# Pairing the Vector engine's straight-block sums over one contiguous product ring, with h0 and y_row turned into small rings

A Trainium2 kernel in raw Bass, reviewed for correctness before it was run.

## The reference

~~~python
import numpy as np
import jax
import jax.numpy as jnp
def _softmax(x, axis=-1):
    return jax.nn.softmax(x, axis=axis)
def _gelu(x):
    return jax.nn.gelu(x, approximate=True)
def _silu(x):
    return jax.nn.silu(x)
def _sigmoid(x):
    return jax.nn.sigmoid(x)
def _layernorm(x, axis=-1, eps=1e-05):
    m = jnp.mean(x, axis=axis, keepdims=True)
    v = jnp.var(x, axis=axis, keepdims=True)
    return (x - m) / jnp.sqrt(v + eps)
def _scatter_add(tgt, idx, src, axis=0):
    return tgt.at[idx].add(src)
def _segment_sum(src, seg, n):
    return jax.ops.segment_sum(src, seg, n)
kernel_name = 'mk_dlrm_tower_d1_rec_r8_303dd6'
def setup_inputs(seed: int=0):
    np.random.seed(seed)
    _w = jnp.asarray
    def _rec_inputs():
        import jax
        import jax.numpy as jnp
        _tk = jax.random.key(seed)
        dense_ctx = jax.random.normal(jax.random.fold_in(_tk, 190), (1024, 16), jnp.float32)
        ids = jnp.stack([jax.random.randint(jax.random.fold_in(_tk, 200 + f), (1024,), 0, v, jnp.int32) for f, v in enumerate([12500, 125000, 1000, 12500, 12500, 125000, 12500, 125000, 1000, 1000, 1000, 1000, 1250, 1000, 1250, 12500, 1250, 1000, 12500, 1250, 12500, 12500, 1250, 1000, 1250, 1250, 1000, 1000, 1000, 1000, 1000, 1000])], axis=1)
        tbl_0 = 0.05 * jax.random.normal(jax.random.fold_in(_tk, 500 + 0), (12500, 64), jnp.float32)
        tbl_1 = 0.05 * jax.random.normal(jax.random.fold_in(_tk, 500 + 1), (125000, 64), jnp.float32)
        tbl_2 = 0.05 * jax.random.normal(jax.random.fold_in(_tk, 500 + 2), (1000, 64), jnp.float32)
        tbl_3 = 0.05 * jax.random.normal(jax.random.fold_in(_tk, 500 + 3), (12500, 64), jnp.float32)
        tbl_4 = 0.05 * jax.random.normal(jax.random.fold_in(_tk, 500 + 4), (12500, 64), jnp.float32)
        tbl_5 = 0.05 * jax.random.normal(jax.random.fold_in(_tk, 500 + 5), (125000, 64), jnp.float32)
        tbl_6 = 0.05 * jax.random.normal(jax.random.fold_in(_tk, 500 + 6), (12500, 64), jnp.float32)
        tbl_7 = 0.05 * jax.random.normal(jax.random.fold_in(_tk, 500 + 7), (125000, 64), jnp.float32)
        tbl_8 = 0.05 * jax.random.normal(jax.random.fold_in(_tk, 500 + 8), (1000, 64), jnp.float32)
        tbl_9 = 0.05 * jax.random.normal(jax.random.fold_in(_tk, 500 + 9), (1000, 64), jnp.float32)
        tbl_10 = 0.05 * jax.random.normal(jax.random.fold_in(_tk, 500 + 10), (1000, 64), jnp.float32)
        tbl_11 = 0.05 * jax.random.normal(jax.random.fold_in(_tk, 500 + 11), (1000, 64), jnp.float32)
        tbl_12 = 0.05 * jax.random.normal(jax.random.fold_in(_tk, 500 + 12), (1250, 64), jnp.float32)
        tbl_13 = 0.05 * jax.random.normal(jax.random.fold_in(_tk, 500 + 13), (1000, 64), jnp.float32)
        tbl_14 = 0.05 * jax.random.normal(jax.random.fold_in(_tk, 500 + 14), (1250, 64), jnp.float32)
        tbl_15 = 0.05 * jax.random.normal(jax.random.fold_in(_tk, 500 + 15), (12500, 64), jnp.float32)
        tbl_16 = 0.05 * jax.random.normal(jax.random.fold_in(_tk, 500 + 16), (1250, 64), jnp.float32)
        tbl_17 = 0.05 * jax.random.normal(jax.random.fold_in(_tk, 500 + 17), (1000, 64), jnp.float32)
        tbl_18 = 0.05 * jax.random.normal(jax.random.fold_in(_tk, 500 + 18), (12500, 64), jnp.float32)
        tbl_19 = 0.05 * jax.random.normal(jax.random.fold_in(_tk, 500 + 19), (1250, 64), jnp.float32)
        tbl_20 = 0.05 * jax.random.normal(jax.random.fold_in(_tk, 500 + 20), (12500, 64), jnp.float32)
        tbl_21 = 0.05 * jax.random.normal(jax.random.fold_in(_tk, 500 + 21), (12500, 64), jnp.float32)
        tbl_22 = 0.05 * jax.random.normal(jax.random.fold_in(_tk, 500 + 22), (1250, 64), jnp.float32)
        tbl_23 = 0.05 * jax.random.normal(jax.random.fold_in(_tk, 500 + 23), (1000, 64), jnp.float32)
        tbl_24 = 0.05 * jax.random.normal(jax.random.fold_in(_tk, 500 + 24), (1250, 64), jnp.float32)
        tbl_25 = 0.05 * jax.random.normal(jax.random.fold_in(_tk, 500 + 25), (1250, 64), jnp.float32)
        tbl_26 = 0.05 * jax.random.normal(jax.random.fold_in(_tk, 500 + 26), (1000, 64), jnp.float32)
        tbl_27 = 0.05 * jax.random.normal(jax.random.fold_in(_tk, 500 + 27), (1000, 64), jnp.float32)
        tbl_28 = 0.05 * jax.random.normal(jax.random.fold_in(_tk, 500 + 28), (1000, 64), jnp.float32)
        tbl_29 = 0.05 * jax.random.normal(jax.random.fold_in(_tk, 500 + 29), (1000, 64), jnp.float32)
        tbl_30 = 0.05 * jax.random.normal(jax.random.fold_in(_tk, 500 + 30), (1000, 64), jnp.float32)
        tbl_31 = 0.05 * jax.random.normal(jax.random.fold_in(_tk, 500 + 31), (1000, 64), jnp.float32)
        _rk = jax.random.fold_in(_tk, 7)
        W_top1 = 0.0441942 * jax.random.normal(jax.random.fold_in(_tk, 801), (512, 512), jnp.float32)
        W_top2 = 0.0441942 * jax.random.normal(jax.random.fold_in(_tk, 802), (512, 256), jnp.float32)
        W_top3 = 0.0625 * jax.random.normal(jax.random.fold_in(_tk, 803), (256, 1), jnp.float32)
        b_top1 = jnp.zeros((512,), jnp.float32)
        b_top2 = jnp.zeros((256,), jnp.float32)
        return (dense_ctx, ids, tbl_0, tbl_1, tbl_2, tbl_3, tbl_4, tbl_5, tbl_6, tbl_7, tbl_8, tbl_9, tbl_10, tbl_11, tbl_12, tbl_13, tbl_14, tbl_15, tbl_16, tbl_17, tbl_18, tbl_19, tbl_20, tbl_21, tbl_22, tbl_23, tbl_24, tbl_25, tbl_26, tbl_27, tbl_28, tbl_29, tbl_30, tbl_31, W_top1, b_top1, W_top2, b_top2, W_top3)
    dense_ctx, ids, tbl_0, tbl_1, tbl_2, tbl_3, tbl_4, tbl_5, tbl_6, tbl_7, tbl_8, tbl_9, tbl_10, tbl_11, tbl_12, tbl_13, tbl_14, tbl_15, tbl_16, tbl_17, tbl_18, tbl_19, tbl_20, tbl_21, tbl_22, tbl_23, tbl_24, tbl_25, tbl_26, tbl_27, tbl_28, tbl_29, tbl_30, tbl_31, W_top1, b_top1, W_top2, b_top2, W_top3 = _rec_inputs()
    def _L0_rec_setup():
        import jax, jax.numpy as jnp
        import numpy as np
        B = 256
        NUM_FIELDS = 32
        EMBED = 64
        P = NUM_FIELDS * (NUM_FIELDS - 1) // 2
        _ROW, _COL = np.triu_indices(NUM_FIELDS, k=1)
        ROW_IDX = jnp.asarray(_ROW, dtype=jnp.int32)
        COL_IDX = jnp.asarray(_COL, dtype=jnp.int32)
        key = jax.random.key(seed)
        k1, k2 = jax.random.split(key)
        emb_inputs = jax.random.normal(k1, (B, NUM_FIELDS, EMBED), dtype=jnp.float32)
        fan_in = P * EMBED
        fan_out = EMBED
        std = float(np.sqrt(2.0 / (fan_in + fan_out)))
        kernel = jax.random.normal(k2, (EMBED, P, EMBED), dtype=jnp.float32) * std
        return {'emb_inputs': emb_inputs, 'kernel': kernel}
    _L0_rec_all = _L0_rec_setup()
    _L0_rec_in = {k: v for k, v in _L0_rec_all.items() if k in ('kernel',)}
    del _L0_rec_all
    return {'dense_ctx': dense_ctx, 'ids': ids, 'tbl_0': tbl_0, 'tbl_1': tbl_1, 'tbl_2': tbl_2, 'tbl_3': tbl_3, 'tbl_4': tbl_4, 'tbl_5': tbl_5, 'tbl_6': tbl_6, 'tbl_7': tbl_7, 'tbl_8': tbl_8, 'tbl_9': tbl_9, 'tbl_10': tbl_10, 'tbl_11': tbl_11, 'tbl_12': tbl_12, 'tbl_13': tbl_13, 'tbl_14': tbl_14, 'tbl_15': tbl_15, 'tbl_16': tbl_16, 'tbl_17': tbl_17, 'tbl_18': tbl_18, 'tbl_19': tbl_19, 'tbl_20': tbl_20, 'tbl_21': tbl_21, 'tbl_22': tbl_22, 'tbl_23': tbl_23, 'tbl_24': tbl_24, 'tbl_25': tbl_25, 'tbl_26': tbl_26, 'tbl_27': tbl_27, 'tbl_28': tbl_28, 'tbl_29': tbl_29, 'tbl_30': tbl_30, 'tbl_31': tbl_31, 'W_top1': W_top1, 'b_top1': b_top1, 'W_top2': W_top2, 'b_top2': b_top2, 'W_top3': W_top3, 'L0_rec_kernel': _L0_rec_in['kernel']}
def reference(dense_ctx, ids, tbl_0, tbl_1, tbl_2, tbl_3, tbl_4, tbl_5, tbl_6, tbl_7, tbl_8, tbl_9, tbl_10, tbl_11, tbl_12, tbl_13, tbl_14, tbl_15, tbl_16, tbl_17, tbl_18, tbl_19, tbl_20, tbl_21, tbl_22, tbl_23, tbl_24, tbl_25, tbl_26, tbl_27, tbl_28, tbl_29, tbl_30, tbl_31, W_top1, b_top1, W_top2, b_top2, W_top3, L0_rec_kernel):
    import jax
    import jax.numpy as jnp
    def _L0_rec_ref(emb_inputs, kernel):
        import jax, jax.numpy as jnp
        import numpy as np
        B = 256
        NUM_FIELDS = 32
        EMBED = 64
        P = NUM_FIELDS * (NUM_FIELDS - 1) // 2
        _ROW, _COL = np.triu_indices(NUM_FIELDS, k=1)
        ROW_IDX = jnp.asarray(_ROW, dtype=jnp.int32)
        COL_IDX = jnp.asarray(_COL, dtype=jnp.int32)
        p = emb_inputs[:, ROW_IDX]
        q = emb_inputs[:, COL_IDX]
        return jnp.einsum('bne,hne,bnh->bn', p, kernel, q)
    e = jnp.stack([tbl_0[ids[:, 0]], tbl_1[ids[:, 1]], tbl_2[ids[:, 2]], tbl_3[ids[:, 3]], tbl_4[ids[:, 4]], tbl_5[ids[:, 5]], tbl_6[ids[:, 6]], tbl_7[ids[:, 7]], tbl_8[ids[:, 8]], tbl_9[ids[:, 9]], tbl_10[ids[:, 10]], tbl_11[ids[:, 11]], tbl_12[ids[:, 12]], tbl_13[ids[:, 13]], tbl_14[ids[:, 14]], tbl_15[ids[:, 15]], tbl_16[ids[:, 16]], tbl_17[ids[:, 17]], tbl_18[ids[:, 18]], tbl_19[ids[:, 19]], tbl_20[ids[:, 20]], tbl_21[ids[:, 21]], tbl_22[ids[:, 22]], tbl_23[ids[:, 23]], tbl_24[ids[:, 24]], tbl_25[ids[:, 25]], tbl_26[ids[:, 26]], tbl_27[ids[:, 27]], tbl_28[ids[:, 28]], tbl_29[ids[:, 29]], tbl_30[ids[:, 30]], tbl_31[ids[:, 31]]], axis=1)
    z = _L0_rec_ref(e, L0_rec_kernel)
    z = z.reshape(z.shape[0], -1)
    h = jnp.concatenate([z, dense_ctx], axis=1)
    h = jnp.maximum(h @ W_top1 + b_top1, 0.0)
    h = jnp.maximum(h @ W_top2 + b_top2, 0.0)
    y = h @ W_top3
    return y
_drawn_inputs = setup_inputs
def setup_inputs(seed=0):
    import zlib
    import numpy as np
    out = dict(_drawn_inputs(seed))
    spreads = {'b_top1': (0.0, 0.1), 'b_top2': (0.0, 0.1)}
    factors = {'tbl_0': 8.0,
     'tbl_1': 8.0,
     'tbl_2': 8.0,
     'tbl_3': 8.0,
     'tbl_4': 8.0,
     'tbl_5': 8.0,
     'tbl_6': 8.0,
     'tbl_7': 8.0,
     'tbl_8': 8.0,
     'tbl_9': 8.0,
     'tbl_10': 8.0,
     'tbl_11': 8.0,
     'tbl_12': 8.0,
     'tbl_13': 8.0,
     'tbl_14': 8.0,
     'tbl_15': 8.0,
     'tbl_16': 8.0,
     'tbl_17': 8.0,
     'tbl_18': 8.0,
     'tbl_19': 8.0,
     'tbl_20': 8.0,
     'tbl_21': 8.0,
     'tbl_22': 8.0,
     'tbl_23': 8.0,
     'tbl_24': 8.0,
     'tbl_25': 8.0,
     'tbl_26': 8.0,
     'tbl_27': 8.0,
     'tbl_28': 8.0,
     'tbl_29': 8.0,
     'tbl_30': 8.0,
     'tbl_31': 8.0,
     'L0_rec_kernel': 8.0}
    for name, (base, spread) in spreads.items():
        noise = np.random.default_rng([zlib.crc32(name.encode()), seed]).standard_normal(out[name].shape)
        drawn = base * np.exp(spread * noise) if base else spread * noise
        out[name] = jnp.asarray(drawn.astype(out[name].dtype))
    for name, factor in factors.items():
        out[name] = (out[name] * factor).astype(out[name].dtype)
    return out
~~~

## The kernel before

This version passed the check below.

~~~python
from contextlib import ExitStack
from dataclasses import dataclass
import numpy as np
import concourse.bass as bass
from concourse import mybir
F32 = mybir.dt.float32
I32 = mybir.dt.int32
ALU = mybir.AluOpType
ACT = mybir.ActivationFunctionType
AX_X = mybir.AxisListType.X
P = 128
FIELDS = 32
EMBED = 64
BATCH = 1024
DENSE = 16
HID1, HID2 = 512, 256
TILES = BATCH // P
PAIRS = FIELDS * (FIELDS - 1) // 2
HALVES = 2
SLOTS = 8
BANK = SLOTS * EMBED
GROUPS = 4
GROUP = FIELDS // GROUPS
GROUP_PAIRS = GROUP // 2
@dataclass(frozen=True)
class Work:
    lower: tuple
    upper: tuple
    products: tuple
    slots: int = SLOTS
    def pieces(self):
        both = [(0, *p) for p in self.lower], [(1, *p) for p in self.upper]
        return [p for k in range(2) for side in both for p in side[k:k + 1]]
def full(m, c):
    return Work(((m, 0, SLOTS),), ((m, 0, SLOTS),), ((0, SLOTS, SLOTS * c, SLOTS * c),))
def own_first(g):
    m, f = GROUP_PAIRS * g, GROUP * g
    return Work(((m + 1, 0, 3), (m + 2, 3, 4)), ((m + 1, 0, 2), (m + 2, 2, 5)),
                ((0, 2, f, f), (2, 1, f + 3, f + 4), (3, 4, f, f)), 7)
def own_last(g):
    m, f = GROUP_PAIRS * g, GROUP * g
    return Work(((m, 0, 1), (m + 3, 1, 6)), ((m + 3, 0, 7),), ((0, 1, f + 1, f + 6), (1, 6, f, f)), 7)
def plan_blocks():
    def fulls(m):
        return [full(m, c) for c in range(m // GROUP_PAIRS)]
    blocks = [
        own_first(0), own_last(0), *fulls(4), *fulls(5), *fulls(6), own_first(1), *fulls(7), own_last(1),
        *fulls(8), *fulls(9), *fulls(10), own_first(2), *fulls(11), own_last(2),
        *fulls(12), *fulls(13), *fulls(14), own_first(3), *fulls(15)[:2], own_last(3), *fulls(15)[2:]]
    order = "SSSTTSSSTSSTTTST" "TSTSSSTTTSTSTTST"
    plan = list(zip(blocks, [kind == "T" for kind in order], strict=True))
    assert all(len(b.products) == 1 for b, turned in plan if turned)
    return plan
PLAN = plan_blocks()
BLOCKS = [b for b, _ in PLAN]
TURNED = [t for _, t in PLAN]
NB = len(BLOCKS)
NT = sum(TURNED)
NS = NB - NT
K_AT = [EMBED * sum(b.slots for b in BLOCKS[:n]) for n in range(NB + 1)]
T_INDEX = [sum(TURNED[:n]) for n in range(NB)]
S_INDEX = [n - T_INDEX[n] for n in range(NB)]
TURNED_AT = [n for n in range(NB) if TURNED[n]]
FIRST_PARTS = [(0, 4), (4, 6), (6, 8), (8, 10), (10, 12), (12, 14), (14, 16)]
SECOND_PARTS = [(0, 4), (4, 8), (8, 12), (12, 16)]
PARTS = [(0, 8), (8, 12), (12, 16)]
def parts_of(t):
    return (FIRST_PARTS, SECOND_PARTS)[t] if t < 2 else PARTS
def part_of(parts, n):
    return next(p for p, (_, stop) in enumerate(parts) if max(piece[0] for piece in BLOCKS[n].lower) < stop)
LOW = SLOTS // 2
ON_DVE = 4
USLOTS = 3
SRING = 5
TRING = 13
EMBS = 2
GATHER_AT = [
    ("u", 9), ("u", 10), ("u", 12), ("mlp", 2), ("u", 13), ("u", 14), ("u", 15), ("u", 17), ("u", 18), ("mlp", 3),
    ("u", 19), ("u", 21), ("u", 22), ("pick", 0), ("pick", 3), ("u", 24), ("u", 26), ("pick", 4), ("pick", 7),
    ("u", 28), ("u", 29), ("u", 31), ("pick", 10)]
OWN_GATHER_AT = [
    ("u", 0), ("u", 1), ("u", 3), ("pick", 15), ("u", 4), ("u", 5), ("u", 6), ("u", 8), ("mlp", 0)]
FIRST_GATHERS = {10: ("turn", 0), 12: ("u", 0), 14: ("u", 1), 16: ("turn", 1), 18: ("u", 2), 20: ("u", 3),
                 21: ("turn", 2), 22: ("u", 4), 23: ("u", 5), 24: ("u", 6), 25: ("turn", 3), 26: ("u", 7),
                 27: ("u", 8), 28: ("u", 9), 29: ("turn", 4), 30: ("u", 10), 31: ("u", 11)}
SECOND_GATHERS = [
    ("u", 12), ("u", 13), ("u", 14), ("u", 15), ("turn", 5), ("u", 16), ("u", 17), ("u", 18), ("u", 19), ("u", 20),
    ("turn", 6), ("u", 21), ("u", 22), ("u", 24), ("u", 25), ("pick", 1), ("u", 26), ("u", 27), ("pick", 5),
    ("u", 28), ("u", 29), ("u", 30), ("u", 31)]
assert len(GATHER_AT) + len(OWN_GATHER_AT) == FIELDS and len(SECOND_GATHERS) == len(GATHER_AT)
def gather_step(t, f):
    early = f < len(GATHER_AT)
    tile, step = (t - 1, GATHER_AT[f]) if early else (t, OWN_GATHER_AT[f - len(GATHER_AT)])
    return tile, step
def places(n):
    b = BLOCKS[n]
    found = []
    for half, side in enumerate((b.lower, b.upper)):
        with_k = {at + d: 2 * m + half for m, at, w in side for d in range(w)}
        other = {p[0] + d: p[2 + half] + d for p in b.products for d in range(p[1])}
        found += [(half * SLOTS + s, with_k[s], other[s]) for s in range(b.slots)]
    return found
def act_slots(n):
    return [s for s, _, _ in places(n)][:HALVES * BLOCKS[n].slots - ON_DVE]
ACT_COLUMN = [sum(len(act_slots(k)) for k in range(n) if not TURNED[k]) for n in range(NB)]
ON_ACT = sum(len(act_slots(n)) for n in range(NB) if not TURNED[n])
STRAIGHT = ON_ACT + NS * ON_DVE
S_CHUNKS = (STRAIGHT + DENSE) // P
T_CHUNKS = NT * HALVES * SLOTS // P
LAST_STRAIGHT = max(n for n in range(NB) if not TURNED[n])
LAST_ON_ACT = BLOCKS[LAST_STRAIGHT].slots
LAST_SHARED = ACT_COLUMN[LAST_STRAIGHT] + LAST_ON_ACT
CHUNKS = S_CHUNKS + T_CHUNKS
QUAD = 32
PICK = T_CHUNKS * P
assert (STRAIGHT + DENSE) % P == 0 and (NT * HALVES * SLOTS) % P == 0 and CHUNKS == 4
def sum_place(b, half, d):
    return d % T_CHUNKS, QUAD * (half * HALVES + d // T_CHUNKS), b
def pair_row(i, j):
    i, j = min(i, j), max(i, j)
    return i * (2 * FIELDS - i - 1) // 2 + j - i - 1
def w1_rows():
    rows = [None] * (T_CHUNKS * P)
    for n in range(NB):
        if TURNED[n]:
            for s, j, i in places(n):
                chunk, quad, place = sum_place(T_INDEX[n], s // SLOTS, s % SLOTS // 2)
                rows[chunk * P + quad + 2 * place + s % 2] = pair_row(i, j)
    straight = [n for n in range(NB) if not TURNED[n]]
    rows += [pair_row(i, j) for n in straight for s, i, j in places(n) if s in act_slots(n)]
    rows += [pair_row(i, j) for n in straight for s, i, j in places(n) if s not in act_slots(n)]
    return rows + list(range(PAIRS, PAIRS + DENSE))
K_PER_LOAD = 2
K_WITH_PART = [4, 6, 8, 10, 12, 14, 16]
FIRST_TURN_AT = {0: 0, 2: 1, 4: 2, 7: 3, 10: 4, 16: 5, 21: 6}
EARLY_TURN_AT = 27
FIRST_EARLY_TURN_AT = 28
SECOND_TURN_AT = {0: 1, 5: 2, 12: 3}
TURN_AT = {3: 1, 12: 2}
def own_turns(t):
    return SECOND_TURN_AT if t == 1 else TURN_AT
def early_turn(t, n):
    return t + 1 < TILES and n == (EARLY_TURN_AT if t else FIRST_EARLY_TURN_AT)
def slot_uses():
    uses = []
    for t in range(TILES):
        for n in range(NB):
            if t == 0 and n in FIRST_TURN_AT:
                uses.append(("turn", 0, FIRST_TURN_AT[n]))
            uses.append(("u", t, n))
            if t > 0 and n in own_turns(t):
                uses.append(("turn", t, own_turns(t)[n]))
            if early_turn(t, n):
                uses.append(("turn", t + 1, 0))
    return uses
SLOT_USE = {use: at for at, use in enumerate(slot_uses())}
def used(t, n):
    return SLOT_USE["u", t, n] + 1
def turned(t, n):
    return SLOT_USE["turn", t, part_of(parts_of(t), n)] + 1
assert all(turned(t, n) < used(t, n) for t in range(TILES) for n in range(NB))
PORTION = NT // 4
LATE_SPREAD_AT, HIDDEN1_AT, LATE_HIDDEN1_AT, HIDDEN2_AT, SUMS_AT, LATE_SUMS_AT, SPREAD_AT = 3, 8, 12, 18, 23, 27, 31
LAST_SPREAD_AT = 29
PICKS_AT = [SUMS_AT, LATE_SUMS_AT, SPREAD_AT, LATE_SPREAD_AT]
MLP_STEPS_AT = [HIDDEN1_AT, HIDDEN1_AT, LATE_HIDDEN1_AT, HIDDEN2_AT]
STEPS = 3
LOGIT = CHUNKS - 1
def build(nc, ids, tables, k_pairs, dense, w1, b1, w2, b2, w3, ident, pick, out):
    with ExitStack() as ctx:
        def sb(name, shape, dt=F32):
            return ctx.enter_context(nc.sbuf_tensor(name, shape, dt))
        def sem(name):
            return ctx.enter_context(nc.semaphore(name))
        k_sb = sb("k_sb", [P, K_AT[NB]])
        emb = [sb(f"emb{u}", [P, FIELDS * EMBED]) for u in range(EMBS)]
        emb_t = [sb(f"emb_t{u}", [P, FIELDS // 2, P]) for u in range(2)]
        prod_s = [sb(f"prod_s{s}", [P, HALVES * BANK]) for s in range(SRING)]
        prod_t = [sb(f"prod_t{s}", [P, HALVES * BANK]) for s in range(TRING)]
        h0 = [sb(f"h0_{t}", [P, STRAIGHT + DENSE]) for t in range(TILES)]
        h0_t = sb("h0_t", [P, CHUNKS, P])
        h1_t = sb("h1_t", [P, 4, P])
        h2_t = sb("h2_t", [P, 2, P])
        y_row = sb("y_row", [1, BATCH])
        w1_sb = sb("w1_sb", [P, 4, HID1])
        w2_sb = sb("w2_sb", [P, 4, HID2])
        w3_sb = sb("w3_sb", [P, 2])
        b1_sb = sb("b1_sb", [P, 4])
        b2_sb = sb("b2_sb", [P, 2])
        id_sb = sb("id_sb", [P, P])
        pick_sb = sb("pick_sb", [P, 62])
        ids_sb = sb("ids_sb", [P, TILES, FIELDS], I32)
        u_ps = [ctx.enter_context(nc.psum_tensor(f"u_ps{s}", [P, HALVES * BANK], F32)) for s in range(USLOTS)]
        side_ps = ctx.enter_context(nc.psum_tensor("side_ps", [P, 4, P], F32))
        acc_ps = ctx.enter_context(nc.psum_tensor("acc_ps", [P, 2, 2 * P], F32))
        first_ids_loaded = sem("first_ids_loaded")
        ids_loaded = sem("ids_loaded")
        id_loaded = sem("id_loaded")
        pick_loaded = sem("pick_loaded")
        weights_loaded = sem("weights_loaded")
        dense_loaded = sem("dense_loaded")
        first_gathered = [sem(f"first_gathered{p}") for p in range(len(FIRST_PARTS))]
        second_gathered = [sem(f"second_gathered{p}") for p in range(len(SECOND_PARTS))]
        gathered = [[sem(f"gathered{b}_{p}") for p in range(len(PARTS))] for b in range(EMBS)]
        k_loaded = [sem(f"k_loaded{c}") for c in range(K_WITH_PART[-1])]
        slot_filled = sem("slot_filled")
        slot_emptied = sem("slot_emptied")
        summed_v = sem("summed_v")
        summed_a = sem("summed_a")
        acc_copied = sem("acc_copied")
        picked = sem("picked")
        mlp_mm = sem("mlp_mm")
        mlp_step = sem("mlp_step")
        logit_mm = sem("logit_mm")
        side_copied = sem("side_copied")
        last_turned = sem("last_turned")
        last_copied = sem("last_copied")
        last_h1_mm = sem("last_h1_mm")
        last_h1_a = sem("last_h1_a")
        last_h1_v = sem("last_h1_v")
        last_h2_mm = sem("last_h2_mm")
        last_h2_a = sem("last_h2_a")
        last_h2_v = sem("last_h2_v")
        y_copied = sem("y_copied")
        stored = sem("stored")
        last = TILES - 1
        h1_ps = [u_ps[SLOT_USE["u", last, n] % USLOTS][:, half * BANK:half * BANK + P]
                 for n in (NB - 3, NB - 2) for half in range(2)]
        h2_ps = [u_ps[SLOT_USE["u", last, NB - 1] % USLOTS][:, half * BANK:half * BANK + P] for half in range(2)]
        spread_ps = acc_ps[:, (last + 1) % 2].rearrange("p (c b) -> p c b", c=S_CHUNKS)
        block = ctx.enter_context(nc.Block())
        @block.gpsimd
        def _(pool):
            pool.wait_ge(first_ids_loaded, 16)
            for t in range(TILES):
                if t == 1:
                    pool.wait_ge(ids_loaded, 16)
                for f in range(FIELDS):
                    part = next(p for p, (_, stop) in enumerate(parts_of(t)) if f < 2 * stop)
                    arrived = (first_gathered, second_gathered)[t][part] if t < 2 else gathered[t % EMBS][part]
                    if t == 0 and f in FIRST_GATHERS or t == 1 and f < len(SECOND_GATHERS):
                        kind, at = SECOND_GATHERS[f] if t else FIRST_GATHERS[f]
                        if kind == "pick":
                            pool.wait_ge(picked, at + 1)
                        else:
                            pool.wait_ge(slot_emptied, SLOT_USE[kind, 0, at] + 1)
                    elif t > 0:
                        tile, (kind, at) = gather_step(t, f)
                        if kind == "u":
                            pool.wait_ge(slot_filled, used(tile, at))
                        elif kind == "pick":
                            of = tile - 1 if at >= 3 * PORTION else tile
                            pool.wait_ge(picked, of * NT + at + 1)
                        else:
                            pool.wait_ge(mlp_step, (tile - 1) * len(MLP_STEPS_AT) + at + 1)
                    nc.gpsimd.indirect_dma_start(
                        emb[t % EMBS][:, f * EMBED:(f + 1) * EMBED], None, tables[f],
                        bass.IndirectOffsetOnAxis(ap=ids_sb[:, t, f:f + 1], axis=0),
                    ).then_inc(arrived, 16)
        @block.sync
        def _(sp):
            by_tile = ids.rearrange("(t p) f -> p t f", p=P)
            sp.dma_start(ids_sb[:, 0], by_tile[:, 0]).then_inc(first_ids_loaded, 16)
            sp.dma_start(id_sb[:], ident).then_inc(id_loaded, 16)
            sp.dma_start(ids_sb[:, 1:], by_tile[:, 1:]).then_inc(ids_loaded, 16)
            c = 0
            for p, stop in enumerate(K_WITH_PART):
                while c < stop:
                    if c == 1 or (c > 1 and c == K_WITH_PART[p - 1]):
                        first, last = FIRST_PARTS[p]
                        sp.wait_ge(first_gathered[p], 16 * 2 * (last - first))
                    cols = slice(K_AT[c * K_PER_LOAD], K_AT[min((c + 1) * K_PER_LOAD, NB)])
                    sp.dma_start(k_sb[:, cols], k_pairs[:, cols]).then_inc(k_loaded[c], 16)
                    c += 1
            sp.dma_start(pick_sb[:], pick).then_inc(pick_loaded, 16)
            for t in range(TILES):
                sp.dma_start(h0[t][:, STRAIGHT:], dense[bass.ts(t, P), :]).then_inc(dense_loaded, 16)
            sp.dma_start(w1_sb[:], w1.rearrange("(c p) n -> p c n", p=P)).then_inc(weights_loaded, 16)
            sp.dma_start(w2_sb[:], w2.rearrange("(c p) n -> p c n", p=P)).then_inc(weights_loaded, 16)
            sp.dma_start(w3_sb[:], w3).then_inc(weights_loaded, 16)
            sp.dma_start(b1_sb[:], b1).then_inc(weights_loaded, 16)
            sp.dma_start(b2_sb[:], b2).then_inc(weights_loaded, 16)
            for t in range(TILES):
                sp.wait_ge(y_copied, t + 1)
                sp.dma_start(out[:, bass.ts(t, P)], y_row[:, bass.ts(t, P)]).then_inc(stored, 16)
            sp.wait_ge(stored, 16 * TILES)
        @block.scalar
        def _(act):
            def sum_block(t, n):
                act.wait_ge(slot_emptied, used(t, n))
                product = prod_s[(t * NS + S_INDEX[n]) % SRING]
                here = act_slots(n)[:LAST_ON_ACT] if (t, n) == (last, LAST_STRAIGHT) else act_slots(n)
                for at, s in enumerate(here):
                    slot = product[:, s * EMBED:(s + 1) * EMBED]
                    column = ACT_COLUMN[n] + at
                    done = nc.scalar.activation(slot, slot, ACT.Copy, accum_out=acc_ps[:, t % 2, column:column + 1])
                done.then_inc(summed_a, 1)
            def copy_acc(t):
                act.wait_ge(summed_a, (t + 1) * NS)
                stop = ON_ACT if t < last else LAST_SHARED
                nc.scalar.activation(h0[t][:, :stop], acc_ps[:, t % 2, :stop], ACT.Copy).then_inc(acc_copied, 1)
            def copy_spread(t):
                act.wait_ge(mlp_mm, 3 * t + 1)
                nc.scalar.activation(h0_t[:], side_ps[:], ACT.Copy).then_inc(side_copied, 1)
            def hidden1(t):
                act.wait_ge(mlp_mm, 3 * t + 2)
                for m in range(4):
                    done = nc.scalar.activation(h1_t[:, m], side_ps[:, m], ACT.Relu, bias=b1_sb[:, m:m + 1])
                done.then_inc(side_copied, 1)
            def hidden2(t):
                act.wait_ge(mlp_mm, 3 * t + 3)
                for m in range(2):
                    done = nc.scalar.activation(h2_t[:, m], side_ps[:, m], ACT.Relu, bias=b2_sb[:, m:m + 1])
                done.then_inc(side_copied, 1)
            def copy_logit(t):
                act.wait_ge(logit_mm, t + 1)
                if t + 1 < TILES:
                    act.wait_ge(picked, (t + 1) * NT + PORTION)
                nc.scalar.activation(y_row[:, bass.ts(t, P)], side_ps[0:1, LOGIT], ACT.Copy).then_inc(y_copied, 1)
            for t in range(TILES):
                if t == 1:
                    act.wait_ge(weights_loaded, 80)
                for n in range(NB):
                    if t > 0 and n == SUMS_AT:
                        copy_logit(t - 1)
                    if not TURNED[n]:
                        sum_block(t, n)
                    if t > 0 and n == 0:
                        copy_acc(t - 1)
                    if t > 0 and n == LATE_SPREAD_AT:
                        copy_spread(t - 1)
                    if t > 0 and n == LATE_HIDDEN1_AT:
                        hidden1(t - 1)
                    if t > 0 and n == HIDDEN2_AT:
                        hidden2(t - 1)
            copy_acc(last)
            act.wait_ge(picked, TILES * NT)
            nc.scalar.activation(h0_t[:, :T_CHUNKS], side_ps[:, :T_CHUNKS], ACT.Copy).then_inc(last_copied, 1)
            act.wait_ge(last_turned, 1)
            nc.scalar.activation(h0_t[:, T_CHUNKS:], spread_ps, ACT.Copy).then_inc(last_copied, 1)
            for m in (0, 2):
                act.wait_ge(last_h1_mm, m + 1)
                nc.scalar.activation(h1_t[:, m], h1_ps[m], ACT.Relu, bias=b1_sb[:, m:m + 1]).then_inc(last_h1_a, 1)
            act.wait_ge(last_h2_mm, 1)
            nc.scalar.activation(h2_t[:, 0], h2_ps[0], ACT.Relu, bias=b2_sb[:, 0:1]).then_inc(last_h2_a, 1)
            copy_logit(last)
        @block.vector
        def _(dve):
            def copy_turned(t, part):
                at = SLOT_USE["turn", t, part]
                dve.wait_ge(slot_filled, at + 1)
                first, last = parts_of(t)[part]
                turned_half = u_ps[at % USLOTS][:].rearrange("p (h m b) -> p m h b", h=HALVES, b=P // 2)
                nc.vector.tensor_copy(emb_t[t % 2][:, first:last, :].rearrange("p m (h b) -> p m h b", h=HALVES),
                                      turned_half[:, :last - first]).then_inc(slot_emptied, 1)
            def multiply(t, n):
                at = SLOT_USE["u", t, n]
                dve.wait_ge(slot_filled, at + 1)
                u = u_ps[at % USLOTS][:].rearrange("p (h x) -> p h x", h=HALVES)
                if TURNED[n]:
                    at = t * NT + T_INDEX[n]
                    if at >= TRING:
                        dve.wait_ge(picked, at - TRING + 1)
                    (_, _, i0, _), = BLOCKS[n].products
                    low = emb_t[t % 2][:, i0 // 2:i0 // 2 + LOW, :].rearrange("p k b -> p (k b)")
                    done = nc.vector.tensor_tensor(
                        prod_t[at % TRING][:].rearrange("p (h x) -> p h x", h=HALVES), u,
                        low.unsqueeze(1).to_broadcast([P, HALVES, BANK]), ALU.mult)
                else:
                    at = t * NS + S_INDEX[n]
                    if at >= SRING:
                        dve.wait_ge(summed_a, at - SRING + 1)
                        dve.wait_ge(summed_v, at - SRING + 1)
                    product = prod_s[at % SRING][:].rearrange("p (h x) -> p h x", h=HALVES)
                    by_field = emb[t % EMBS][:].rearrange("p (f e) -> p f e", e=EMBED)
                    for s, w, lower, upper in BLOCKS[n].products:
                        cols = slice(s * EMBED, (s + w) * EMBED)
                        if lower == upper:
                            low = emb[t % EMBS][:, lower * EMBED:(lower + w) * EMBED]
                            low = low.unsqueeze(1).to_broadcast([P, HALVES, w * EMBED])
                        else:
                            low = by_field[:, lower:upper + 1:upper - lower]
                        done = nc.vector.tensor_tensor(product[:, :, cols], u[:, :, cols], low, ALU.mult)
                done.then_inc(slot_emptied, 1)
            def sum_block(t, n):
                dve.wait_ge(slot_emptied, used(t, n))
                product = prod_s[(t * NS + S_INDEX[n]) % SRING]
                if (t, n) == (last, LAST_STRAIGHT):
                    upper = product[:, BANK:BANK + (ON_ACT - LAST_SHARED) * EMBED]
                    nc.vector.tensor_reduce(h0[t][:, LAST_SHARED:ON_ACT],
                                            upper.rearrange("p (n e) -> p n e", e=EMBED), AX_X, ALU.add)
                stop = (SLOTS + BLOCKS[n].slots) * EMBED
                cols = slice(stop - ON_DVE * EMBED, stop)
                column = ON_ACT + S_INDEX[n] * ON_DVE
                nc.vector.tensor_reduce(h0[t][:, column:column + ON_DVE],
                                        product[:, cols].rearrange("p (n e) -> p n e", e=EMBED), AX_X, ALU.add,
                                        ).then_inc(summed_v, 1)
            for t in range(TILES):
                for n in range(NB):
                    if t == 0 and n in FIRST_TURN_AT:
                        copy_turned(0, FIRST_TURN_AT[n])
                    multiply(t, n)
                    if t > 0 and n in own_turns(t):
                        copy_turned(t, own_turns(t)[n])
                    if early_turn(t, n):
                        copy_turned(t + 1, 0)
                    if n > 0 and not TURNED[n - 1]:
                        sum_block(t, n - 1)
                if not TURNED[NB - 1]:
                    sum_block(t, NB - 1)
            dve.wait_ge(weights_loaded, 80)
            for m in (1, 3):
                dve.wait_ge(last_h1_mm, m + 1)
                nc.vector.tensor_scalar(h1_t[:, m], h1_ps[m], b1_sb[:, m:m + 1], 0.0, ALU.add, ALU.max,
                                        ).then_inc(last_h1_v, 1)
            dve.wait_ge(last_h2_mm, 2)
            nc.vector.tensor_scalar(h2_t[:, 1], h2_ps[1], b2_sb[:, 1:2], 0.0, ALU.add, ALU.max).then_inc(last_h2_v, 1)
        @block.tensor
        def _(pe):
            def slot_free(at):
                if at >= USLOTS:
                    pe.wait_ge(slot_emptied, at - USLOTS + 1)
                return u_ps[at % USLOTS]
            def turn_part(t, part):
                first, stop = parts_of(t)[part]
                if t < 2:
                    pe.wait_ge((first_gathered, second_gathered)[t][part], 16 * 2 * (stop - first))
                else:
                    pe.wait_ge(gathered[t % EMBS][part], 16 * 2 * (stop - first) * (t // EMBS))
                u = slot_free(SLOT_USE["turn", t, part])
                for m in range(first, stop):
                    for half in range(HALVES):
                        rows = slice(half * P // 2, (half + 1) * P // 2)
                        at = half * BANK + (m - first) * P // 2
                        done = nc.tensor.transpose(u[:, at:at + P // 2],
                                                   emb[t % EMBS][rows, 2 * m * EMBED:(2 * m + 2) * EMBED],
                                                   id_sb[rows, rows])
                done.then_inc(slot_filled, 1)
            def block_u(t, n):
                pe.wait_ge(slot_emptied, turned(t, n))
                u = slot_free(SLOT_USE["u", t, n])
                if t == 0:
                    pe.wait_ge(k_loaded[n // K_PER_LOAD], 16)
                if TURNED[n]:
                    (m, _, _), = BLOCKS[n].lower
                    for d in range(LOW):
                        for half in range(HALVES):
                            rows = slice(half * EMBED, (half + 1) * EMBED)
                            done = nc.tensor.matmul(
                                u[:, half * BANK + d * P:half * BANK + (d + 1) * P],
                                k_sb[rows, K_AT[n] + d * P:K_AT[n] + (d + 1) * P],
                                emb_t[t % 2][rows, m], start=True, stop=True)
                else:
                    for half, m, s, w in BLOCKS[n].pieces():
                        rows = slice(half * EMBED, (half + 1) * EMBED)
                        done = nc.tensor.matmul(
                            u[:, half * BANK + s * EMBED:half * BANK + (s + w) * EMBED], emb_t[t % 2][rows, m],
                            k_sb[rows, K_AT[n] + s * EMBED:K_AT[n] + (s + w) * EMBED], start=True, stop=True)
                done.then_inc(slot_filled, 1)
            def pick_sums(t, first, stop):
                for b in range(first, stop):
                    at = t * NT + b
                    pe.wait_ge(slot_emptied, used(t, TURNED_AT[b]))
                    for half in range(HALVES):
                        for d in range(0, LOW, T_CHUNKS):
                            _, quad, place = sum_place(b, half, d)
                            cols = slice(half * BANK + d * P, half * BANK + d * P + PICK)
                            done = nc.tensor.matmul(
                                side_ps[quad:quad + QUAD, :T_CHUNKS].rearrange("p c b -> p (c b)"),
                                pick_sb[:, 30 - 2 * place:62 - 2 * place], prod_t[at % TRING][:, cols],
                                start=(b == 0), stop=(b == NT - 1))
                    done.then_inc(picked, 1)
            def sums(t):
                if t > 0:
                    logit(t - 1)
                pick_sums(t, 0, PORTION)
            def late_sums(t):
                if t > 0:
                    pe.wait_ge(y_copied, t)
                pick_sums(t, PORTION, 2 * PORTION)
            def late_spread(t):
                pick_sums(t, 3 * PORTION, NT)
                spread_straight(t, side_ps[:, T_CHUNKS:]).then_inc(mlp_mm, 1)
            def spread_straight(t, to):
                pe.wait_ge(summed_v, (t + 1) * NS)
                pe.wait_ge(acc_copied, t + 1)
                for c in range(S_CHUNKS):
                    done = nc.tensor.transpose(to[:, c], h0[t][:, c * P:(c + 1) * P], id_sb[:])
                return done
            def hidden1(t, portion):
                if portion == 0:
                    pe.wait_ge(side_copied, STEPS * t + 1)
                for m in range(2 * portion, 2 * portion + 2):
                    for c in range(4):
                        done = nc.tensor.matmul(side_ps[:, m], w1_sb[:, c, m * P:(m + 1) * P], h0_t[:, c],
                                                start=(c == 0), stop=(c == 3))
                    if m == 3:
                        done.then_inc(mlp_mm, 1)
                    else:
                        done.then_inc(mlp_step, 1)
            def hidden2(t):
                pe.wait_ge(side_copied, STEPS * t + 2)
                for m in range(2):
                    for c in range(4):
                        done = nc.tensor.matmul(side_ps[:, m], w2_sb[:, c, m * P:(m + 1) * P], h1_t[:, c],
                                                start=(c == 0), stop=(c == 3))
                    if m == 1:
                        done.then_inc(mlp_mm, 1)
                    else:
                        done.then_inc(mlp_step, 1)
            def logit(t):
                pe.wait_ge(side_copied, STEPS * t + 3)
                logit_sums().then_inc(logit_mm, 1)
            def logit_sums():
                for c in range(2):
                    done = nc.tensor.matmul(side_ps[0:1, LOGIT], w3_sb[:, c:c + 1], h2_t[:, c],
                                            start=(c == 0), stop=(c == 1))
                return done
            def last_hidden1(m, first, stop):
                for c in range(first, stop):
                    done = nc.tensor.matmul(h1_ps[m], w1_sb[:, c, m * P:(m + 1) * P], h0_t[:, c],
                                            start=(c == 0), stop=(c == CHUNKS - 1))
                return done
            def last_hidden2():
                pe.wait_ge(slot_emptied, used(last, NB - 1))
                for c in range(4):
                    if c % 2 == 0:
                        pe.wait_ge(last_h1_a, c // 2 + 1)
                    else:
                        pe.wait_ge(last_h1_v, c // 2 + 1)
                    for m in range(2):
                        done = nc.tensor.matmul(h2_ps[m], w2_sb[:, c, m * P:(m + 1) * P], h1_t[:, c],
                                                start=(c == 0), stop=(c == 3))
                        if c == 3:
                            done.then_inc(last_h2_mm, 1)
            pe.wait_ge(id_loaded, 16)
            for t in range(TILES):
                if t == 1:
                    pe.wait_ge(weights_loaded, 80)
                    pe.wait_ge(dense_loaded, 16 * TILES)
                for n in range(NB):
                    if t == 0 and n in FIRST_TURN_AT:
                        turn_part(0, FIRST_TURN_AT[n])
                    block_u(t, n)
                    if t > 0:
                        if n == LATE_SPREAD_AT:
                            late_spread(t - 1)
                        if n == HIDDEN1_AT:
                            hidden1(t - 1, 0)
                        if n == LATE_HIDDEN1_AT:
                            hidden1(t - 1, 1)
                        if n == HIDDEN2_AT:
                            hidden2(t - 1)
                        if n in own_turns(t):
                            turn_part(t, own_turns(t)[n])
                    if n == SUMS_AT:
                        if t == 0:
                            pe.wait_ge(pick_loaded, 16)
                        sums(t)
                    if n == LATE_SUMS_AT:
                        late_sums(t)
                    if early_turn(t, n):
                        turn_part(t + 1, 0)
                    if n == (SPREAD_AT if t + 1 < TILES else LAST_SPREAD_AT):
                        pick_sums(t, 2 * PORTION, 3 * PORTION)
            pick_sums(last, 3 * PORTION, NT - 1)
            pick_sums(last, NT - 1, NT)
            spread_straight(last, spread_ps).then_inc(last_turned, 1)
            pe.wait_ge(slot_emptied, used(last, NB - 2))
            pe.wait_ge(last_copied, 1)
            for m in range(4):
                last_hidden1(m, 0, T_CHUNKS)
            pe.wait_ge(last_copied, 2)
            for m in range(4):
                last_hidden1(m, T_CHUNKS, CHUNKS).then_inc(last_h1_mm, 1)
            last_hidden2()
            pe.wait_ge(last_h2_a, 1)
            pe.wait_ge(last_h2_v, 1)
            logit_sums().then_inc(logit_mm, 1)
def by_partition(v):
    return np.ascontiguousarray(np.asarray(v).reshape(-1, P).T)
def k_by_block(k):
    blocks = np.empty((HALVES * EMBED, K_AT[NB]), k.dtype)
    for n in range(NB):
        for s, with_k, other in places(n):
            pair = k[:, pair_row(with_k, other)]
            half, at = s // SLOTS, K_AT[n] + s % SLOTS * EMBED
            blocks[half * EMBED:(half + 1) * EMBED, at:at + EMBED] = pair if with_k > other else pair.T
    return blocks
def kernel(**inputs):
    import concourse.bacc as bacc
    from concourse.bass_utils import run_bass_kernel_spmd
    pick = np.zeros((P, 62), np.float32)
    pick[:EMBED, 30] = 1
    pick[EMBED:, 31] = 1
    arrays = {
        "ids": np.asarray(inputs["ids"]),
        "k_pairs": np.ascontiguousarray(k_by_block(np.asarray(inputs["L0_rec_kernel"]))),
        "dense": np.asarray(inputs["dense_ctx"]),
        "w1": np.asarray(inputs["W_top1"])[w1_rows()],
        "b1": by_partition(inputs["b_top1"]),
        "w2": np.asarray(inputs["W_top2"]),
        "b2": by_partition(inputs["b_top2"]),
        "w3": by_partition(inputs["W_top3"]),
        "ident": np.eye(P, dtype=np.float32),
        "pick": pick,
    }
    for f in range(FIELDS):
        arrays[f"tbl_{f}"] = np.asarray(inputs[f"tbl_{f}"])
    nc = bacc.Bacc("TRN2", target_bir_lowering=False, num_devices=1)
    ap = {n: nc.dram_tensor(n, a.shape, mybir.dt.from_np(a.dtype), kind="ExternalInput").ap()
          for n, a in arrays.items()}
    out = nc.dram_tensor("out", (1, BATCH), F32, kind="ExternalOutput").ap()
    build(nc, ap["ids"], [ap[f"tbl_{f}"] for f in range(FIELDS)], ap["k_pairs"], ap["dense"],
          ap["w1"], ap["b1"], ap["w2"], ap["b2"], ap["w3"], ap["ident"], ap["pick"], out)
    r = run_bass_kernel_spmd(nc, [arrays], core_ids=[0])
    return r.results[0]["out"].reshape(BATCH, 1)
~~~

## The change

The change halves the number of Vector-engine reductions by summing the last four slots of two consecutive straight blocks in one `tensor_reduce`. For that, the straight products become one tensor of eight adjacent buffers, so that a strided view reaches both blocks. SBUF for the larger ring comes from keeping three `h0` buffers instead of eight and two `y_row` slices instead of eight. Dense columns are reloaded as each `h0` buffer frees, and per-buffer semaphores guard the reuse.

~~~diff
--- before.py
+++ after.py
@@ -59,8 +59,9 @@
 NS = NB - NT
 K_AT = [EMBED * sum(b.slots for b in BLOCKS[:n]) for n in range(NB + 1)]
 T_INDEX = [sum(TURNED[:n]) for n in range(NB)]
 S_INDEX = [n - T_INDEX[n] for n in range(NB)]
+STRAIGHT_AT = [n for n in range(NB) if not TURNED[n]]
 TURNED_AT = [n for n in range(NB) if TURNED[n]]
 FIRST_PARTS = [(0, 4), (4, 6), (6, 8), (8, 10), (10, 12), (12, 14), (14, 16)]
 SECOND_PARTS = [(0, 4), (4, 8), (8, 12), (12, 16)]
 PARTS = [(0, 8), (8, 12), (12, 16)]
@@ -70,9 +71,11 @@
     return next(p for p, (_, stop) in enumerate(parts) if max(piece[0] for piece in BLOCKS[n].lower) < stop)
 LOW = SLOTS // 2
 ON_DVE = 4
 USLOTS = 3
-SRING = 5
+SRING = 8
+H0S = 3
+YS = 2
 TRING = 13
 EMBS = 2
 GATHER_AT = [
     ("u", 9), ("u", 10), ("u", 12), ("mlp", 2), ("u", 13), ("u", 14), ("u", 15), ("u", 17), ("u", 18), ("mlp", 3),
@@ -174,15 +177,15 @@
             return ctx.enter_context(nc.semaphore(name))
         k_sb = sb("k_sb", [P, K_AT[NB]])
         emb = [sb(f"emb{u}", [P, FIELDS * EMBED]) for u in range(EMBS)]
         emb_t = [sb(f"emb_t{u}", [P, FIELDS // 2, P]) for u in range(2)]
-        prod_s = [sb(f"prod_s{s}", [P, HALVES * BANK]) for s in range(SRING)]
+        prod_s = sb("prod_s", [P, SRING * HALVES * BANK])
         prod_t = [sb(f"prod_t{s}", [P, HALVES * BANK]) for s in range(TRING)]
-        h0 = [sb(f"h0_{t}", [P, STRAIGHT + DENSE]) for t in range(TILES)]
+        h0 = [sb(f"h0_{t}", [P, STRAIGHT + DENSE]) for t in range(H0S)]
         h0_t = sb("h0_t", [P, CHUNKS, P])
         h1_t = sb("h1_t", [P, 4, P])
         h2_t = sb("h2_t", [P, 2, P])
-        y_row = sb("y_row", [1, BATCH])
+        y_row = sb("y_row", [1, YS * P])
         w1_sb = sb("w1_sb", [P, 4, HID1])
         w2_sb = sb("w2_sb", [P, 4, HID2])
         w3_sb = sb("w3_sb", [P, 2])
         b1_sb = sb("b1_sb", [P, 4])
@@ -197,9 +200,9 @@
         ids_loaded = sem("ids_loaded")
         id_loaded = sem("id_loaded")
         pick_loaded = sem("pick_loaded")
         weights_loaded = sem("weights_loaded")
-        dense_loaded = sem("dense_loaded")
+        dense_loaded = [sem(f"dense_loaded{b}") for b in range(H0S)]
         first_gathered = [sem(f"first_gathered{p}") for p in range(len(FIRST_PARTS))]
         second_gathered = [sem(f"second_gathered{p}") for p in range(len(SECOND_PARTS))]
         gathered = [[sem(f"gathered{b}_{p}") for p in range(len(PARTS))] for b in range(EMBS)]
         k_loaded = [sem(f"k_loaded{c}") for c in range(K_WITH_PART[-1])]
@@ -221,14 +224,17 @@
         last_h2_mm = sem("last_h2_mm")
         last_h2_a = sem("last_h2_a")
         last_h2_v = sem("last_h2_v")
         y_copied = sem("y_copied")
-        stored = sem("stored")
+        stored = [sem(f"stored{b}") for b in range(YS)]
         last = TILES - 1
         h1_ps = [u_ps[SLOT_USE["u", last, n] % USLOTS][:, half * BANK:half * BANK + P]
                  for n in (NB - 3, NB - 2) for half in range(2)]
         h2_ps = [u_ps[SLOT_USE["u", last, NB - 1] % USLOTS][:, half * BANK:half * BANK + P] for half in range(2)]
         spread_ps = acc_ps[:, (last + 1) % 2].rearrange("p (c b) -> p c b", c=S_CHUNKS)
+        def buffer(t, n):
+            at = (t * NS + S_INDEX[n]) % SRING
+            return prod_s[:, at * HALVES * BANK:(at + 1) * HALVES * BANK]
         block = ctx.enter_context(nc.Block())
         @block.gpsimd
         def _(pool):
             pool.wait_ge(first_ids_loaded, 16)
@@ -272,24 +278,29 @@
                     cols = slice(K_AT[c * K_PER_LOAD], K_AT[min((c + 1) * K_PER_LOAD, NB)])
                     sp.dma_start(k_sb[:, cols], k_pairs[:, cols]).then_inc(k_loaded[c], 16)
                     c += 1
             sp.dma_start(pick_sb[:], pick).then_inc(pick_loaded, 16)
-            for t in range(TILES):
-                sp.dma_start(h0[t][:, STRAIGHT:], dense[bass.ts(t, P), :]).then_inc(dense_loaded, 16)
+            def load_dense(t):
+                sp.dma_start(h0[t % H0S][:, STRAIGHT:], dense[bass.ts(t, P), :]).then_inc(dense_loaded[t % H0S], 16)
+            for t in range(H0S):
+                load_dense(t)
             sp.dma_start(w1_sb[:], w1.rearrange("(c p) n -> p c n", p=P)).then_inc(weights_loaded, 16)
             sp.dma_start(w2_sb[:], w2.rearrange("(c p) n -> p c n", p=P)).then_inc(weights_loaded, 16)
             sp.dma_start(w3_sb[:], w3).then_inc(weights_loaded, 16)
             sp.dma_start(b1_sb[:], b1).then_inc(weights_loaded, 16)
             sp.dma_start(b2_sb[:], b2).then_inc(weights_loaded, 16)
             for t in range(TILES):
                 sp.wait_ge(y_copied, t + 1)
-                sp.dma_start(out[:, bass.ts(t, P)], y_row[:, bass.ts(t, P)]).then_inc(stored, 16)
-            sp.wait_ge(stored, 16 * TILES)
+                sp.dma_start(out[:, bass.ts(t, P)], y_row[:, bass.ts(t % YS, P)]).then_inc(stored[t % YS], 16)
+                if t + H0S < TILES:
+                    load_dense(t + H0S)
+            for b in range(YS):
+                sp.wait_ge(stored[b], 16 * (TILES // YS))
         @block.scalar
         def _(act):
             def sum_block(t, n):
                 act.wait_ge(slot_emptied, used(t, n))
-                product = prod_s[(t * NS + S_INDEX[n]) % SRING]
+                product = buffer(t, n)
                 here = act_slots(n)[:LAST_ON_ACT] if (t, n) == (last, LAST_STRAIGHT) else act_slots(n)
                 for at, s in enumerate(here):
                     slot = product[:, s * EMBED:(s + 1) * EMBED]
                     column = ACT_COLUMN[n] + at
@@ -297,9 +308,9 @@
                 done.then_inc(summed_a, 1)
             def copy_acc(t):
                 act.wait_ge(summed_a, (t + 1) * NS)
                 stop = ON_ACT if t < last else LAST_SHARED
-                nc.scalar.activation(h0[t][:, :stop], acc_ps[:, t % 2, :stop], ACT.Copy).then_inc(acc_copied, 1)
+                nc.scalar.activation(h0[t % H0S][:, :stop], acc_ps[:, t % 2, :stop], ACT.Copy).then_inc(acc_copied, 1)
             def copy_spread(t):
                 act.wait_ge(mlp_mm, 3 * t + 1)
                 nc.scalar.activation(h0_t[:], side_ps[:], ACT.Copy).then_inc(side_copied, 1)
             def hidden1(t):
@@ -315,9 +326,11 @@
             def copy_logit(t):
                 act.wait_ge(logit_mm, t + 1)
                 if t + 1 < TILES:
                     act.wait_ge(picked, (t + 1) * NT + PORTION)
-                nc.scalar.activation(y_row[:, bass.ts(t, P)], side_ps[0:1, LOGIT], ACT.Copy).then_inc(y_copied, 1)
+                if t >= YS:
+                    act.wait_ge(stored[t % YS], 16 * (t // YS))
+                nc.scalar.activation(y_row[:, bass.ts(t % YS, P)], side_ps[0:1, LOGIT], ACT.Copy).then_inc(y_copied, 1)
             for t in range(TILES):
                 if t == 1:
                     act.wait_ge(weights_loaded, 80)
                 for n in range(NB):
@@ -369,10 +382,10 @@
                 else:
                     at = t * NS + S_INDEX[n]
                     if at >= SRING:
                         dve.wait_ge(summed_a, at - SRING + 1)
-                        dve.wait_ge(summed_v, at - SRING + 1)
-                    product = prod_s[at % SRING][:].rearrange("p (h x) -> p h x", h=HALVES)
+                        dve.wait_ge(summed_v, (at - SRING) // 2 + 1)
+                    product = buffer(t, n).rearrange("p (h x) -> p h x", h=HALVES)
                     by_field = emb[t % EMBS][:].rearrange("p (f e) -> p f e", e=EMBED)
                     for s, w, lower, upper in BLOCKS[n].products:
                         cols = slice(s * EMBED, (s + w) * EMBED)
                         if lower == upper:
@@ -381,21 +394,28 @@
                         else:
                             low = by_field[:, lower:upper + 1:upper - lower]
                         done = nc.vector.tensor_tensor(product[:, :, cols], u[:, :, cols], low, ALU.mult)
                 done.then_inc(slot_emptied, 1)
-            def sum_block(t, n):
-                dve.wait_ge(slot_emptied, used(t, n))
-                product = prod_s[(t * NS + S_INDEX[n]) % SRING]
-                if (t, n) == (last, LAST_STRAIGHT):
-                    upper = product[:, BANK:BANK + (ON_ACT - LAST_SHARED) * EMBED]
-                    nc.vector.tensor_reduce(h0[t][:, LAST_SHARED:ON_ACT],
+            def sum_two(t, k):
+                first, second = STRAIGHT_AT[k], STRAIGHT_AT[k + 1]
+                dve.wait_ge(slot_emptied, used(t, second))
+                if (t, second) == (last, LAST_STRAIGHT):
+                    upper = buffer(t, second)[:, BANK:BANK + (ON_ACT - LAST_SHARED) * EMBED]
+                    nc.vector.tensor_reduce(h0[t % H0S][:, LAST_SHARED:ON_ACT],
                                             upper.rearrange("p (n e) -> p n e", e=EMBED), AX_X, ALU.add)
-                stop = (SLOTS + BLOCKS[n].slots) * EMBED
-                cols = slice(stop - ON_DVE * EMBED, stop)
-                column = ON_ACT + S_INDEX[n] * ON_DVE
-                nc.vector.tensor_reduce(h0[t][:, column:column + ON_DVE],
-                                        product[:, cols].rearrange("p (n e) -> p n e", e=EMBED), AX_X, ALU.add,
-                                        ).then_inc(summed_v, 1)
+                step = HALVES * BANK + (BLOCKS[second].slots - BLOCKS[first].slots) * EMBED
+                start = (t * NS + k) % SRING * HALVES * BANK + (SLOTS + BLOCKS[first].slots - ON_DVE) * EMBED
+                column = ON_ACT + k * ON_DVE
+                nc.vector.tensor_reduce(h0[t % H0S][:, column:column + 2 * ON_DVE].rearrange("p (k n) -> p k n", k=2),
+                                        two_runs(start, step), AX_X, ALU.add).then_inc(summed_v, 1)
+            def two_runs(start, step):
+                both = prod_s[:, start:start + 2 * step] if start + 2 * step <= SRING * HALVES * BANK else None
+                if both is None:
+                    both = prod_s[:, start + ON_DVE * EMBED - step:start + ON_DVE * EMBED + step]
+                    return both.rearrange("p (k x) -> p k x", k=2)[:, :, step - ON_DVE * EMBED:].rearrange(
+                        "p k (n e) -> p k n e", e=EMBED)
+                return both.rearrange("p (k x) -> p k x", k=2)[:, :, :ON_DVE * EMBED].rearrange(
+                    "p k (n e) -> p k n e", e=EMBED)
             for t in range(TILES):
                 for n in range(NB):
                     if t == 0 and n in FIRST_TURN_AT:
                         copy_turned(0, FIRST_TURN_AT[n])
@@ -403,12 +423,12 @@
                     if t > 0 and n in own_turns(t):
                         copy_turned(t, own_turns(t)[n])
                     if early_turn(t, n):
                         copy_turned(t + 1, 0)
-                    if n > 0 and not TURNED[n - 1]:
-                        sum_block(t, n - 1)
+                    if n > 0 and not TURNED[n - 1] and S_INDEX[n - 1] % 2 == 1:
+                        sum_two(t, S_INDEX[n - 1] - 1)
                 if not TURNED[NB - 1]:
-                    sum_block(t, NB - 1)
+                    sum_two(t, NS - 2)
             dve.wait_ge(weights_loaded, 80)
             for m in (1, 3):
                 dve.wait_ge(last_h1_mm, m + 1)
                 nc.vector.tensor_scalar(h1_t[:, m], h1_ps[m], b1_sb[:, m:m + 1], 0.0, ALU.add, ALU.max,
@@ -481,12 +501,13 @@
             def late_spread(t):
                 pick_sums(t, 3 * PORTION, NT)
                 spread_straight(t, side_ps[:, T_CHUNKS:]).then_inc(mlp_mm, 1)
             def spread_straight(t, to):
-                pe.wait_ge(summed_v, (t + 1) * NS)
+                pe.wait_ge(dense_loaded[t % H0S], 16 * (t // H0S + 1))
+                pe.wait_ge(summed_v, (t + 1) * NS // 2)
                 pe.wait_ge(acc_copied, t + 1)
                 for c in range(S_CHUNKS):
-                    done = nc.tensor.transpose(to[:, c], h0[t][:, c * P:(c + 1) * P], id_sb[:])
+                    done = nc.tensor.transpose(to[:, c], h0[t % H0S][:, c * P:(c + 1) * P], id_sb[:])
                 return done
             def hidden1(t, portion):
                 if portion == 0:
                     pe.wait_ge(side_copied, STEPS * t + 1)
@@ -536,9 +557,8 @@
             pe.wait_ge(id_loaded, 16)
             for t in range(TILES):
                 if t == 1:
                     pe.wait_ge(weights_loaded, 80)
-                    pe.wait_ge(dense_loaded, 16 * TILES)
                 for n in range(NB):
                     if t == 0 and n in FIRST_TURN_AT:
                         turn_part(0, FIRST_TURN_AT[n])
                     block_u(t, n)
~~~

## The check

The check is the build for the chip, then a run in the instruction-level simulator with its race detector on. The run must end, and the outputs must be finite and agree with the reference within bounds. The ways it can end:

A. it passes
B. a data race: two accesses to the same memory (SBUF, PSUM or DRAM) that nothing orders, a PSUM bank conflict among them
C. a semaphore race: a wait that different increments can meet, or an increment or clear that is not ordered with a wait and can change what the wait sees
D. deadlock or hang: instructions wait on each other for ever, whether the build finds the cycle, the simulator stops, or the run times out
E. NaN or inf turns up in an output or on the way
F. wrong values: finite, but they differ from the reference by more than the check allows
G. a read of memory that was never written or still holds another tile's data, or an access out of bounds
H. the build refuses the kernel: no space, an operand or instruction that the hardware rules do not allow, or a check of the builder such as low-precision accumulation
I. the chip stops the program with an error

## The review, before the run

**Paired view.** `order` gives `STRAIGHT_AT = [0,1,2,5,6,7,9,10,14,17,19,20,21,25,27,30]`, so `NS` is 16. With `SRING = 8`, `t * NS % SRING` is 0, so an even `k` lands on buffers `k % 8` and `k % 8 + 1` and never wraps.

The pairs have slots (7,7), (8,7), (8,7), (8,8), (7,7), (8,8), (8,8), (7,7). For (2,5), start is 2048+768 = 2816 and step is 960. The second run starts at 3776 = 3·1024+704, which is slot 11 of a seven-slot block, as required.

For buffers 6 and 7, `start + 2 * step` is 8960 with eight slots, or 8896 with seven. Both exceed 8192, so the fallback runs. It slices 6144..8192 or 6080..8128, and the last 256 elements of each half are exactly start and start+step. Both slices stay in bounds.

The output `column:column + 2 * ON_DVE` ends at 176+56+8 = 240 = `STRAIGHT`. The order matches `w1_rows`: first block's four, then second's. Shapes are [P,2,4,64] to [P,2,4].

**Calls and `summed_v`.** `sum_two` runs at n = 2, 6, 8, 11, 18, 21, 26, 31: eight per tile. Block 31 is turned, so the tail call does not fire. PE waits `(t + 1) * NS // 2` = 8(t+1), which matches.

**`prod_s` reuse.** Block `at` overwrites `at - 8`. `summed_a` must reach `at - SRING + 1`, and `summed_v` must reach `(at - SRING) // 2 + 1`, which is that block's pair. That pair's second block is at most `at - 7` and its sum is issued earlier in DVE order, so DVE cannot block itself. `dve.wait_ge(slot_emptied, used(t, second))` covers both products.

ACT writes its slots in place while DVE reads the pair. The bytes are disjoint: ACT has slots 0–11, or 0–6 and 8–10, and DVE has the last four. In the last block ACT stops after seven slots and DVE takes slots 8–10 as before.

This place deserves the least trust. The two-run read spans the second buffer's ACT slots without touching them, so a checker that used the span instead of the pattern would object.

**`h0` ring of three.** PE reads `h0[t % H0S]` at tile t+1, n=3.
- DVE rewrites it in tile t+3, after `slot_filled` increments that PE issues later than those transposes.
- ACT rewrites it in `copy_acc(t+3)`, after `copy_spread(t)` has waited on `mlp_mm`.
- SP reloads dense after `y_copied >= t+1`, which follows spread, hidden layers and logit of tile t.
- The special reduce at tile 7 rewrites columns 173–175 that ACT wrote in `copy_acc(4)`. DVE's tile-7 waits on `summed_a` come after that copy in ACT order.

**`dense_loaded`.** Three loads are issued up front and five more in the store loop. The wait is `16 * (t // H0S + 1)`; tile 7 needs 48 from loads 1, 4 and 7. Load t+3 is issued only after PE passed tile t's wait, so increments cannot mix. No cycle: tile t's load needs only `y_copied >= t-2`.

**`y_row` ring of two.** ACT waits `stored[t % YS] >= 16 * (t // YS)`, which is store t-2. Store t on that semaphore follows ACT's copy. The final waits need 64 each, from four stores each.

**Space.** The old tensors total about 201,500 bytes per partition. The change adds 12,288 for the ring and frees 5,120 and 3,072, giving about 205,600. The Trainium skill's SBUF page leaves about 208 KiB, or 212,992 bytes. About 62 semaphores are used.

**Untouched.** Gather throttling, PSUM slots, `acc_ps` halves, `side_ps` steps and the last-tile MLP keep their waits. None depended on the old `summed_v` counts except the two places updated. Each slot's sum is the same reduction, so numerics do not move. Every `h0` column is written before the transpose.

Chances: A 0.88, B 0.05, C 0.01, D 0.01, E 0.005, F 0.015, G 0.01, H 0.015, I 0.005.

Forecast: A

## The result

The version passed the check. It also gave the right result on a Trainium2 chip.

## Why

No earlier try and no run with a part left out is shown. The reasons below come from the code, and every "would have" is not run.

**The paired view.** `start` and `step` assume that the two blocks sit in adjacent buffers. They do because `NS` is 16 and `SRING` is 8. `t * NS` is therefore always a multiple of the ring, and the even `k` passed to `sum_two` puts the pair in buffers `k % 8` and `k % 8 + 1`.

For blocks 2 and 5, `start` is 2816 and `step` is 960. The second run begins at 3776, which is slot 11 of buffer 3, the first of the last four slots of a seven-slot block. In buffers 6 and 7, `start + 2 * step` is 8960 or 8896. Both exceed 8192, so the second arm of `two_runs` slices 6144..8192 or 6080..8128 and takes the tail of each half.

An odd ring such as the old 5 would have paired buffer 4 with buffer 0. The strided view would then have pointed past the end of the tensor.

**Ring reuse.** `summed_v` now counts pairs. `dve.wait_ge(summed_v, (at - SRING) // 2 + 1)` asks for the pair that held block `at - 8`, and the unchanged `summed_a` wait covers ACT's part.

Keeping the old `at - SRING + 1` would have hung. At `at` = 15, which is block 30 of tile 0, it asks for 8. The pair sums earlier in DVE order number 7, at n = 2, 6, 8, 11, 18, 21 and 26. The eighth comes at n = 31, behind the wait, so DVE would have waited on itself. PE's `(t + 1) * NS // 2` had to change with it.

**Product ready before the sum.** `dve.wait_ge(slot_emptied, used(t, second))` covers both blocks, since only DVE increments `slot_emptied`, and it does so in block order. ACT rewrites its own slots in place, and these are disjoint from the last four that DVE reads. The pass shows that the race detector accepted this, although all eight buffers are now one tensor.

**`h0` ring.** PE transposes tile t's `h0` during tile t+1, at `LATE_SPREAD_AT`. The next writers are all later:
- DVE in tile t+3, behind `slot_filled` counts that PE issues after those transposes.
- ACT in `copy_acc(t + 3)`, after its own `copy_spread(t)` has waited on `mlp_mm`.
- SP's `load_dense(t + H0S)`, behind `sp.wait_ge(y_copied, t + 1)`.

With one buffer, DVE's pair sum at n = 2 of tile t+1 would have written columns that PE reads only at n = 3.

**Dense loads.** Each buffer has its own `dense_loaded`, and tile 7 waits for 48 from loads 1, 4 and 7. A second load on one semaphore starts only after the previous tile in that buffer has been consumed. With one shared semaphore, the first three loads would have been in flight on the same count. The Trainium skill's DMA page says that such a count can pass before the earlier load has fully landed.

**`y_row` ring.** `act.wait_ge(stored[t % YS], 16 * (t // YS))` asks for exactly the store of tile t-2. Without it, ACT could have overwritten a slice that a store was still reading.

**Space.** The tensors add up to about 205,600 bytes per partition. The larger ring alone would have made about 213,800, above the roughly 208 KiB that the review cites as usable. Either shrink alone would have fitted by that figure.

**Not settled.** No timing is shown, so whether the pairing is faster is unknown. How much slack the orderings have is also unknown.

## On a chip

DMA engines finishing separately and a Vector read following a Vector write are hazards under real timing; the skill's DMA and Vector pages describe both. The code puts a semaphore wait at each of these places that the change touches, and the chip result shown was right. That result does not show how the kernel behaves over many runs.

## The review in hindsight

The forecast of A was right. Two steps decided it.

The first was working the view out in numbers, "The second run starts at 3776 = 3·1024+704", together with both fallback slices. That closed the layout and bounds questions.

The second was counting the calls, "`sum_two` runs at n = 2, 6, 8, 11, 18, 21, 26, 31: eight per tile", and setting that count against PE's `summed_v` wait, with the pair's earlier place in DVE order settling DVE's own wait. That closed the hang.

The place it trusted least, a checker going by span instead of pattern, did not arise in the run. The review stated that with `SRING = 8` a pair "never wraps". It did not add that no assert in the code requires an even ring, so in this version only the constants keep a pair from wrapping. That leaves the forecast untouched but matters to whoever changes `SRING` next.

## What to carry to other kernels

When one instruction takes over the work of two, recount every wait on its semaphore, the producer's own ring wait included, and check, at every trip of that ring wait and not the first alone, that the count asked for comes from instructions issued earlier. When a strided view joins neighbouring ring buffers, check that no pair wraps and compute the end of the view for the last pair. When per-tile buffers become a small ring, list every later writer of each buffer and the wait that puts it behind the last reader, and give DMA loads that can be in flight together separate semaphores unless the wait is for all of them.
